# A change to a kernel

A Trainium2 kernel in Tile. Each change is traced through the code before it is run; then its result is given, and at the end why.

## The inputs

The reference program's inputs, by name, type and shape:

~~~text
L0_attn_embeddings: float32 [8, 256, 128]
L0_attn_Wq: float32 [16, 128, 8]
L0_attn_bq: float32 [16, 8]
L0_attn_Wk: float32 [16, 128, 8]
L0_attn_bk: float32 [16, 8]
L0_attn_Wv: float32 [16, 128, 8]
L0_attn_bv: float32 [16, 8]
L0_attn_Wo: float32 [128, 128]
L0_attn_bo: float32 [128]
L0_ffn_Wr: float32 [8, 128]
L0_ffn_br: float32 [8]
L0_ffn_W1: float32 [8, 512, 128]
L0_ffn_b1: float32 [8, 512]
L0_ffn_W2: float32 [8, 128, 512]
L0_ffn_b2: float32 [8, 128]
L0_ffn_gamma: float32 [128]
L0_ffn_beta: float32 [128]
L1_attn_miu_x: float32 [1, 1, 128]
L1_attn_lambda_: float32 [5, 1, 1, 128]
L1_attn_A_lora: float32 [128, 160]
L1_attn_B_lora: float32 [5, 32, 128]
L1_attn_td_miu: float32 [1, 1, 128]
L1_attn_td_A: float32 [128, 64]
L1_attn_td_B: float32 [64, 128]
L1_attn_u: float32 [2, 64]
L1_attn_Wr: float32 [128, 128]
L1_attn_Wk: float32 [128, 128]
L1_attn_Wv: float32 [128, 128]
L1_attn_Wg: float32 [128, 128]
L1_attn_Wo: float32 [128, 128]
L1_attn_gn_gamma: float32 [128]
L1_attn_gn_beta: float32 [128]
L1_ffn_theta: float32 [128, 128]
L1_ffn_phi: float32 [128, 128]
L1_ffn_theta_noise: float32 [128, 128]
L1_ffn_phi_noise: float32 [128, 128]
L2_attn_ln_gamma: float32 [128]
L2_attn_ln_beta: float32 [128]
L2_attn_w_qkv: float32 [128, 384]
L2_attn_b_qkv: float32 [384]
L2_attn_w_out: float32 [128, 128]
L2_attn_b_out: float32 [128]
L2_ffn_Wqkv: float32 [6, 128, 3072]
L2_ffn_q_scale: float32 [6, 64]
L2_ffn_k_scale: float32 [6, 64]
L2_ffn_Wo: float32 [6, 1024, 128]
L2_ffn_ln_g: float32 [6, 128]
L2_ffn_ln_b: float32 [6, 128]
L2_ffn_W1: float32 [6, 128, 682]
L2_ffn_b1: float32 [6, 682]
L2_ffn_W2: float32 [6, 341, 128]
L2_ffn_b2: float32 [6, 128]
L3_attn_Wqkv: float32 [128, 384]
L3_attn_Wout: float32 [128, 128]
L3_attn_bout: float32 [128]
L3_ffn_gate_kernel: float32 [128, 8]
L3_ffn_w0_kernel: float32 [8, 128, 256]
L3_ffn_w1_kernel: float32 [8, 128, 256]
L3_ffn_wo_kernel: float32 [8, 256, 128]
~~~

## The kernel

This version passes the check below. Parts that the changes do not touch are left out, as marked.

~~~python
import math
from collections import deque
from contextlib import ExitStack, contextmanager
from itertools import zip_longest
from types import SimpleNamespace
import numpy as np
import concourse.bass as bass
import concourse.tile as tile
from concourse import mybir
from concourse._compat import with_exitstack
F32 = mybir.dt.float32
BF16 = mybir.dt.bfloat16
AF = mybir.ActivationFunctionType
ALU = mybir.AluOpType
AX = mybir.AxisListType
PSUM = bass.MemoryType.PSUM
P = 128
B, S, D = 8, 256, 128
NB = 2
T = NB * S
NG = B // NB
NH = 16
DH = 8
E = 8
DEPTH = 6
L2H = 16
WIN = 32
INNER = 341
NEG = -float(2.0**100)
LNEG = -float(2.0**80)
SH = 20.0
N_STAGES = 12
LN_EXP = "natural_log_exp_and_others"
GE_CHUNKS = ((0, 128), (128, 128), (256, 85))
def _constants():
    f = np.float32
    p = np.arange(P)
    c = {}
    c["ident"] = np.eye(P, dtype=f)
    c["mean"] = np.full((P, P), 1.0 / P, f)
    c["ones"] = np.ones((P, P), f)
    c["iota"] = np.tile(np.arange(E, dtype=f), (P, 1))
    c["krow"] = (p % 32 == DH).astype(f)[:, None]
    c["eps"] = np.tile(
        np.array([1e-5, 2e-5, 2.0**-64, 0.5 * SH * math.log(2.0)], f), (P, 1)
    )
    blk = (p[:, None] // 64 == p[None, :] // 64).astype(f)
    c["blkm"] = blk / f(64)
    z = np.zeros((P, 32), f)
    z[:64, :16] = 1.0
    z[64:, 16:] = 1.0
    c["hsum"] = z
    z = np.zeros((P, 4), f)
    for n, r in enumerate((32, 96, 48, 112)):
        z[r, n] = 1.0
    c["hpick"] = z
    r = np.zeros((P, P), f)
    for m in range(P):
        if m % 2 == 0:
            r[m + 1, m] = -1.0
        else:
            r[m - 1, m] = 1.0
    c["rot2"] = r
    sel = np.zeros((P, 4, P), f)
    for g in range(4):
        for j in range(4):
            for d in range(DH):
                sel[DH * (4 * g + j) + d, g, 32 * j + d] = 1.0
    c["sel"] = sel.reshape(P, -1)
    lev = [np.eye(P, dtype=f)]
    for i in range(7):
        n = 2**i
        q = p // n
        lev.append(((q[:, None] % 2 == 0) & (q[None, :] == q[:, None] + 1)).astype(f))
    c["lev"] = np.concatenate(lev, 1)
    c["cq"] = np.where(p[None, :] > p[:, None], f(NEG), f(0))
    c["ck"] = np.where(p[:, None] > p[None, :], f(NEG), f(0))
    one9 = np.zeros((P, 32), f)
    one9[:, DH] = 1.0
    c["one9"] = one9
    i, key = np.arange(32), np.arange(64)
    ok = (key[None, :] >= i[:, None]) & (key[None, :] <= i[:, None] + WIN)
    m = np.zeros((2, 2, 32, 2, 64), f)
    m[:, 0] = np.where(ok, f(0), f(LNEG))[:, None, :]
    m[:, 1, :, 0, :WIN] = LNEG
    c["lmask"] = m.reshape(P, -1)
    m = np.zeros((2, 2, 32, 4, 32), f)
    m[:, 0] = np.eye(32, dtype=f)[:, None, :]
    m[:, 1, :, 0] = np.eye(32, dtype=f)
    c["lrow"] = m.reshape(P, -1)
    half = np.arange(0, 64, 2, dtype=f)
    inv_freq = f(1.0) / f(10000.0) ** (half / f(64))
    t = np.arange(S, dtype=f)
    fr = t[:, None] * inv_freq[None, :]
    fr = np.concatenate([fr, fr], -1).T
    base = (half + f(0.4 * 64)) / f(1.4 * 64)
    sc = base[None, :] ** ((t - f(S // 2)) / f(WIN // 2))[:, None]
    sc = np.concatenate([sc, sc], -1).T
    two = lambda a: np.concatenate([_partners(a.T).T] * 2, 0).astype(f)
    sgn = np.where(p[:64, None] < 32, f(-1), f(1))
    c["qcos"] = two(np.cos(fr) * sc * f(8.0))
    c["qsin"] = two(np.sin(fr) * sc * f(8.0) * sgn)
    c["kcos"] = two(np.cos(fr) * (f(1.0) / sc))
    c["ksin"] = two(np.sin(fr) * (f(1.0) / sc) * sgn)
    i = np.arange(DH // 2, dtype=f)
    th = np.power(f(10000.0), f(-2.0) * (i - f(1.0)) / f(DH))
    ang = t[:, None] * th[None, :]
    per = lambda a: np.tile(np.repeat(a.T, 2, axis=0), (NH, 1)).astype(f)
    c["rcos"] = per(np.cos(ang))
    c["rsin"] = per(np.sin(ang))
    groups = {
        "c1": ("ident", "mean", "ones", "iota", "krow", "eps"),
        "cs0": ("cq", "ck"),
        "cs1": ("lev", "blkm"),
        "cs2": ("hsum", "hpick", "lmask", "lrow", "qcos", "qsin", "kcos", "ksin"),
        "cs3": ("rot2", "sel", "ck", "one9", "rcos", "rsin"),
    }
    return {n: {k: c[k].astype(f) for k in ks} for n, ks in groups.items()}
def _pack(parts):
    at, n = {}, 0
    for k, v in parts.items():
        at[k] = (n, v.shape[1])
        n += v.shape[1]
    return np.ascontiguousarray(np.concatenate(list(parts.values()), axis=1)), at
def _partners(w):
    w = np.asarray(w)
    return w.reshape(w.shape[:-1] + (2, 32)).swapaxes(-1, -2).reshape(w.shape)
def _pad_heads(w):
    lead = w.shape[:-1]
    out = np.zeros(lead + (4, 4, 32), w.dtype)
    out[..., :DH] = w.reshape(lead + (4, 4, DH))
    return out.reshape(lead + (512,))
def _rows(a, n=P):
    out = np.zeros((n,) + a.shape[1:], a.dtype)
    out[: a.shape[0]] = a
    return out
def _layout(inp):
    g = {k: np.asarray(v) for k, v in inp.items()}
    col = lambda k: g[k].reshape(-1, 1)
    pv = {}
    for k in ("L0_attn_bo", "L0_ffn_gamma", "L0_ffn_beta"):
        pv[k] = col(k)
    pv["L0_ffn_b1"] = g["L0_ffn_b1"].reshape(E * 4, P).T
    for k in ("q", "k"):
        pv["L0_b" + k] = _pad_heads(g["L0_attn_b" + k].reshape(D)).reshape(4, P).T
    for k in ("miu_x", "td_miu", "u", "gn_gamma", "gn_beta"):
        pv["L1_" + k] = col("L1_attn_" + k)
    pv["L1_lambda"] = g["L1_attn_lambda_"].reshape(5, D).T
    for k in ("ln_gamma", "ln_beta", "b_out"):
        pv["L2_" + k] = col("L2_attn_" + k)
    bqkv = g["L2_attn_b_qkv"]
    pv["L2_bq"] = _pad_heads(bqkv[:D]).reshape(4, P).T
    pv["L2_bk"] = _pad_heads(bqkv[D : 2 * D]).reshape(4, P).T
    for i in range(DEPTH):
        for k in ("q_scale", "k_scale"):
            v = _partners(g["L2_ffn_" + k][i])
            pv[f"F{i}_{k}"] = np.concatenate([v, v])[:, None]
            v = v.reshape(32, 2)[:, ::-1].reshape(64)
            pv[f"F{i}_{k}_p"] = np.concatenate([v, v])[:, None]
        for k in ("ln_g", "ln_b", "b2"):
            pv[f"F{i}_{k}"] = g["L2_ffn_" + k][i][:, None]
        b1 = g["L2_ffn_b1"][i].reshape(2, INNER)
        b1 = np.concatenate([b1, np.zeros((2, 384 - INNER), b1.dtype)], 1)
        pv[f"F{i}_b1"] = b1.reshape(6, P).T
    pv["L3_bout"] = col("L3_attn_bout")
    pv["L0_wr"] = g["L0_ffn_Wr"].T
    pv["L3_wr"] = g["L3_ffn_gate_kernel"]
    rows = np.concatenate(
        [g["L0_ffn_br"].ravel(), g["L0_attn_bv"].ravel(), bqkv[2 * D :].ravel()]
    )[None, :]
    w0 = {
        "L0_wq": _pad_heads(g["L0_attn_Wq"].transpose(1, 0, 2).reshape(D, D)),
        "L0_wk": _pad_heads(g["L0_attn_Wk"].transpose(1, 0, 2).reshape(D, D)),
        "L0_wv": g["L0_attn_Wv"].transpose(1, 0, 2).reshape(D, D),
        "L0_wo": g["L0_attn_Wo"],
        "L0_b2": _rows(g["L0_ffn_b2"]),
# ... lines 177 to 207 left out
    a, at = {}, {}
# ... lines 209 to 219 left out
    a["f_w1"] = g["L2_ffn_W1"]
    w2p = np.zeros((DEPTH, 384, D), np.float32)
    w2p[:, :INNER] = g["L2_ffn_W2"]
    a["f_w2"] = w2p.reshape(DEPTH, 3, P, D).transpose(0, 2, 1, 3)
# ... lines 224 to 228 left out
class _Ordered:
    def __init__(self, net, engine):
        self.net, self.engine, self.last = net, engine, None
    @classmethod
    def core(cls, net, nc):
        names = ("vector", "scalar", "gpsimd", "tensor")
        return SimpleNamespace(sync=nc.sync, **{n: cls(net, getattr(nc, n)) for n in names})
    def __getattr__(self, name):
        f = getattr(self.engine, name)
        def call(*args, **kw):
            r = f(*args, **kw)
            if self.last is not None:
                self.net.behind(r.ins, self.last)
            self.last = r.ins
            return r
        return call
class _Net:
    def __init__(self, ctx, tc, ap, at):
        self.tc, self.nc, self.ap, self.at = tc, tc.nc, ap, at
        nc = tc.nc
        self.cp = ctx.enter_context(tc.tile_pool(name="cp", bufs=1))
        self.xp = ctx.enter_context(tc.tile_pool(name="xp", bufs=13))
        self.bd = ctx.enter_context(tc.tile_pool(name="bd", bufs=1))
        self.bank = ctx.enter_context(tc.tile_pool(name="bank", bufs=1, space=PSUM))
# ... lines 253 to 258 left out
        for i in range(NG):
            nc.sync.dma_start(self.x[i], ap["x"][:, T * i : T * (i + 1)])
            if i == 0:
                self.load(self.cp, "pv")
                self.load(self.cp, "w0_rows", src="rows")
    def load(self, pool, name, src=None):
        a = self.ap[src or name]
        t = pool.tile(list(a.shape), F32, name=f"sb_{name}", tag=f"sb_{name}")
        self.nc.sync.dma_start(t, a)
        self.src[name] = t
        return t
    def get(self, key, i=0, n=None):
        for group, at in self.at.items():
            if key in at and group in self.src:
                o, w = at[key]
                return self.src[group][:, o + i : o + (w if n is None else i + n)]
        raise KeyError(key)
    def ps(self, shape=(P, T)):
        if self.psp is None:
            return self.spare()
        return self.psp.tile([P, T], F32, tag="mm", name="mm")
    def work(self, tag, shape=(P, T), bufs=None):
        return self.wp.tile(list(shape), F32, tag=tag, name=tag, bufs=bufs)
    def mm(self, out, lhsT, rhs, start=True, stop=True):
        self.nc.tensor.matmul(out, lhsT=lhsT, rhs=rhs, start=start, stop=stop)
    def table(self, name):
        self.set, self.set_load = name, None
        if name is None:
            return
        self.set_load = self.nc.scalar.preload_act_table_set(name).ins
        for i in self.set_users:
            self.behind(self.set_load, i)
        self.set_users = [self.set_load]
    def behind(self, ins, first):
        self.tc.add_manual_dep(
            ins, first.name,
            mybir.DependencyInfo(mybir.DependencyClass.NoSync, mybir.DependencyReason.DATA),
            reason="activation tables",
        )
    @contextmanager
    def reading(self, name):
        old = self.set
        if old != name:
            self.table(name)
        yield
        if old != name:
            self.table(old)
    def act(self, out, in_, func, **kw):
        ins = self.nc.scalar.activation(out, in_, func, **kw).ins
        if self.set_load is not None:
            self.behind(ins, self.set_load)
        self.set_users.append(ins)
    def rsqrt(self, out, var_ps, eps, scale=1.0, shift=None, tile=None):
        lv = (tile or self.scratch)("lv")
        self.act(lv, var_ps, AF.Ln, bias=self.get("eps", eps, 1), scale=scale)
        bias = 0.0 if shift is None else self.get("eps", shift, 1)
        self.act(out, lv, AF.Exp, bias=bias, scale=-0.5)
    def scratch(self, tag, bufs=None):
        return self.bd.tile([P, T], F32, tag=tag, name=tag, bufs=bufs)
    def spare(self):
        return self.bank.tile([P, T], F32, tag="bank", name="bank")
    def bank1(self, name="acc"):
        return self.accp.tile([P, T], F32, tag="acc", name=name)
    def norm_parts(self, x, mean="mean", eps=0, gamma=None, beta=None, out=None, own=False,
                   bank=None):
        tile = self.work if own else self.scratch
        bank = bank or (self.ps if own else self.spare)
        m = bank()
        self.mm(m, self.get(mean), x)
# ... lines 328 to 342 left out
    def pump(self):
        while self.queue:
            try:
                return next(self.queue[0])
            except StopIteration:
                self.queue.popleft()
    def entered(self, g):
        while g not in self.inp:
            self.pump()
        return self.inp.pop(g)
    def finish(self, g, x):
        self.x[g] = x
        self.queue.append(self.enter(self.at_stage + 1, g))
    def enter(self, k, g):
        x0 = self.x[g]
        if k == len(self.todo):
            self.nc.sync.dma_start(self.ap["out"][:, T * g : T * (g + 1)], x0)
            return
        stage = self.todo[k]
# ... lines 362 to 367 left out
        if stage == 7:
            xo = yield from self.norm_parts(x0, out=self.scratch("t", bufs=2))
            u.base = self.new_x()
            self.nc.gpsimd.tensor_tensor(u.base, x0, xo, ALU.add)
            yield
            u.xn = yield from self.norm_parts(
# ... lines 374 to 379 left out
    def settle(self):
        while self.mid:
            self.pump()
    def new_x(self):
        return self.xp.tile([P, T], F32, tag="x", name="x")
    def router(self, xs, wr, br=None):
        nc = self.nc
        n = 4 * len(xs)
        lg = self.ps()[:, : n * E].rearrange("p (c e) -> p c e", e=E)
        for i, x in enumerate(xs):
            for c in range(4):
                to = lg[:, 4 * i + c, :]
# ... lines 392 to 398 left out
        def first_max(v, k):
# ... lines 400 to 407 left out
            f = self.work("r_f", (P, n))
            nc.vector.tensor_reduce(f, at2, AX.X, ALU.min)
            oh = self.work(f"r_oh{k}", sh)
            nc.vector.tensor_tensor(oh, at2, f.unsqueeze(2).to_broadcast([P, n, E]), ALU.is_equal)
# ... lines 412 to 435 left out
    def experts(self, route, hidden, second, first, last):
        nc = self.nc
        us, acc = {}, {}
        def prepare(g):
            u = us[g] = self.entered(g)
            u.rw = self.router([u.xn], *route)
        def second_layer(u, e, hs):
            o = self.accp.tile([P, T], F32, tag="acc", name="e_o")
            for m in range(4):
                mm = slice(P * m, P * (m + 1))
                for c, h in enumerate(hs):
                    self.mm(o[:, mm], h[:, mm], second(e, c), start=c == 0, stop=c == len(hs) - 1)
            if e == 0:
# ... lines 449 to 475 left out
    def turned(self, a):
        tp = self.spare()
        for m in range(4):
            mm = slice(P * m, P * (m + 1))
            self.nc.tensor.transpose(tp[:, mm], a[:, mm], self.get("ident"))
        return tp
    def ffn0(self):
        nc = self.nc
        self.table(LN_EXP)
        def hidden(u, e):
            hs = []
            for c in range(4):
                h_ps = self.ps()
                self.mm(h_ps, self.m0[e][0][:, P * c : P * (c + 1)], u.xn)
                h = self.work("e_h", bufs=18)
# ... lines 491 to 497 left out
        def first(u):
            tp, bp = self.ps(), self.ps()
            for m in range(4):
                mm = slice(P * m, P * (m + 1))
                nc.tensor.transpose(tp[:E, mm], u.rw[:, m, :], self.get("ident"))
            rt = self.work("r_t", (E, T))
            nc.vector.tensor_copy(rt, tp[:E, :])
            for m in range(4):
                mm = slice(P * m, P * (m + 1))
                self.mm(bp[:, mm], rt[:, mm], self.get("L0_b2")[:E, :])
            a = self.scratch("t", bufs=2)
            nc.scalar.copy(a, bp)
            return a
        def last(u, a):
            tp = self.turned(a)
            s = self.scratch("lv")
            self.nc.vector.tensor_tensor(s, u.xn, tp, ALU.add)
            yield
            y = yield from self.norm_parts(
                s, gamma=self.get("L0_ffn_gamma"), beta=self.get("L0_ffn_beta"),
                out=self.scratch("t", bufs=2))
            x = self.new_x()
            self.nc.vector.scalar_tensor_tensor(x, y, 0.5, u.base, ALU.mult, ALU.add)
            self.finish(u.i, x)
            yield
# ... lines 523 to 525 left out
    def ffn3(self):
        nc = self.nc
        self.table("silu_and_others")
        def hidden(u, e):
            hs = []
            for c in range(2):
                a_ps, b_ps = self.ps(), self.ps()
                w = self.m3[e][0]
                self.mm(a_ps, w[:, P * c : P * (c + 1)], u.xn)
# ... lines 535 to 541 left out
        def last(u, a):
            tp = self.turned(a)
            x = self.new_x()
            self.nc.vector.scalar_tensor_tensor(x, tp, 0.5, u.base, ALU.mult, ALU.add)
            self.finish(u.i, x)
            yield
# ... lines 548 to 550 left out
    def value_rows(self, ones=True):
        self.vbuf = [self.work(f"a_v{i}", (P, 4, NH, 32), bufs=1) for i in range(3)]
        self.n_vbuf = 0
        for v in self.vbuf:
            self.nc.gpsimd.memset(v, 0.0)
            if ones:
                self.nc.gpsimd.memset(v[:, :, :, DH : DH + 1], 1.0)
    def low_masks(self, names):
        self.low = {}
        for n in names:
            a = self.get(n)
            t = self.wp.tile([P, a.shape[-1]], BF16, name=f"low_{n}", tag=f"low_{n}", bufs=1)
            self.nc.vector.tensor_copy(t, a)
            self.low[n] = t
    def max_rows(self):
        self.mneg = [self.work(f"a_mneg{i}", (P, 4, P), bufs=1) for i in range(3)]
        for m in self.mneg:
            self.nc.gpsimd.memset(m, 0.0)
    def values(self, u, wv, bv):
        nc = self.nc
        v = u.v = self.vbuf[self.n_vbuf % 3]
        self.n_vbuf += 1
        vp = self.ps()
        for c in range(4):
            o = vp[:, P * c : P * (c + 1)]
            self.mm(o, u.xn[:, P * c : P * (c + 1)], wv, stop=bv is None)
            if bv is not None:
                self.mm(o, self.get("ones")[0:1, :], bv, start=False)
        nc.vector.tensor_copy(v[:, :, :, :DH], vp.rearrange("p (c h d) -> p c h d", c=4, h=NH))
    def scores(self, jobs):
# ... lines 581 to 594 left out
        for part in range(2):
            for st, a, c, b, heads, mask in jobs:
                half, at, c0, n = parts[mask][part]
                o = b * S
                for h, j in enumerate(heads):
                    r = slice(32 * j, 32 * j + 32)
                    self.nc.tensor.matmul(
# ... lines 602 to 604 left out
    def soft(self, st, n):
        e = self.work("a_e", (P, 2, T), bufs=6)
        self.act(e[:, :, :n], st[:, :, :n], AF.Exp, scale=1.0 / math.sqrt(DH))
        return e
    def weigh(self, q, b, causal):
        if b == 0:
            q.av = self.accp.tile([P, T], F32, tag="acc", name="av")
        for kc in range(2):
            n = P if causal and kc else S
            for j in range(4):
                e = q.e[b, j // 2]
                self.nc.tensor.matmul(
                    q.av[32 * j : 32 * j + 32, S * (b + 1) - n : S * (b + 1)],
                    lhsT=q.unit.v[:, 2 * b + kc, 4 * q.g + j, :],
                    rhs=e[:, j % 2, S * kc : S * kc + n], start=kc == 0, stop=kc == 1,
                    skip_group_check=True)
    def weighed(self, q):
        q.t = self.work("a_av")
        self.nc.vector.tensor_copy(q.t, q.av)
    def divide(self, q):
        nc = self.nc
        tp = self.ps()
        for c in range(4):
            cc = slice(P * c, P * (c + 1))
            nc.tensor.transpose(tp[:, cc], q.t[:, cc], self.get("ident"))
        tv = tp.rearrange("p (c j d) -> p c j d", c=4, j=4)
        rec = self.work("a_rec", (P, 4, 4))
        nc.vector.reciprocal(rec, tv[:, :, :, DH] if q.den is None else q.den)
# ... lines 633 to 637 left out
    def project_out(self, u, wo, bo):
        nc = self.nc
        tp = self.ps()
        for c in range(4):
            cc = slice(P * c, P * (c + 1))
            nc.tensor.transpose(tp[:, cc], u.ctx[:, cc], self.get("ident"))
        ct = self.work("a_ct")
        nc.vector.tensor_copy(ct, tp)
        yield
        o = self.ps()
        self.mm(o, wo, ct)
        x = self.new_x()
# ... lines 650 to 652 left out
    def softmax_quads(self, pre, bq, bk, causal):
# ... lines 654 to 657 left out
        def project(q):
            pp = self.two("pp")
            q.qk = self.work("a_qk", (P, 2, T), bufs=4)
            for n, (w, bias) in enumerate((("wq", bq), ("wk", bk1))):
                self.mm(pp[:, n, :], self.get(pre + w, P * q.g, P), q.unit.xn)
            for n, bias in enumerate((bq, bk1)):
                nc.scalar.activation(q.qk[:, n, :], pp[:, n, :], AF.Identity,
                                     bias=bias[:, q.g : q.g + 1])
            q.mg = self.mneg[q.n % 3]
            q.den = None
        def largest(q, st, b, p):
            at = slice(64 * p + DH, 64 * p + DH + 33, 32)
            if causal:
                for qc in range(2):
                    nc.vector.tensor_reduce(
                        q.mg[:, 2 * b + qc, at], st[:, :, S * qc : S * qc + P * (qc + 1)],
                        AX.X, ALU.max, negate=True)
            else:
                nc.vector.tensor_reduce(
                    q.mg[:, 2 * b : 2 * b + 2, at].rearrange("p c j -> p j c"),
                    st.rearrange("p j (c k) -> p j c k", c=2), AX.X, ALU.max, negate=True)
        def turn(q):
            tp = self.ps()
            for c in range(4):
                nc.tensor.transpose(tp[:, P * c : P * (c + 1)], q.mg[:, c, :], self.get("ident"))
            q.qa = self.work("a_qa")
            nc.vector.tensor_tensor(q.qa, q.qk[:, 0, :], tp, ALU.add)
        def pair(i, q1, q2):
            b, p = i // 2, i % 2
# ... lines 687 to 698 left out
            if q2:
                q2.e[b, 1 - p] = self.soft(s, count)
        def step(q0, q1, q2, q3, pieces, tail):
            if q0:
                project(q0)
            else:
                self.pump()
# ... lines 706 to 723 left out
    def rotated_quads(self):
        nc = self.nc
        def project(q):
# ... lines 727 to 732 left out
            ):
                pp = self.two("pp")
                for n, (w, rhs) in enumerate(parts):
                    self.mm(pp[:, n, :], w, rhs)
                t = self.work(name, (P, 2, T), bufs=3)
# ... lines 738 to 740 left out
        def pair(i, q1):
# ... lines 742 to 751 left out
            nc.vector.tensor_reduce(
                q1.den[:, 2 * b : 2 * b + 2, 2 - 2 * p : 4 - 2 * p].rearrange("p c j -> p j c"),
                e.rearrange("p j (c k) -> p j c k", c=2), AX.X, ALU.add)
        def step(q0, q1, q2, q3, pieces, tail):
            if q0:
                project(q0)
            else:
                self.pump()
# ... lines 760 to 784 left out
        def first_pieces(i):
            if i < NG:
                while i not in self.inp:
                    yield self.pump()
                u = self.entered(i)
                yield from before(u)
                qs.extend(SimpleNamespace(n=4 * i + g, unit=u, g=g, e={}) for g in range(4))
            yield None
            while True:
                yield self.pump()
        at = lambda t: qs[t] if 0 <= t < len(qs) else None
# ... lines 796 to 809 left out
    def attn0(self):
        def before(u):
            self.values(u, self.get("L0_wv"), self.src["w0_rows"][:, E : E + D])
            yield
        quads = lambda: self.softmax_quads("L0_", self.get("L0_bq"), self.get("L0_bk"), True)
        self.attention(quads, before, self.get("L0_wo"), self.get("L0_attn_bo"), 3)
    def attn2(self):
        def before(u):
            self.values(u, self.get("L2_wv"), self.src["w0_rows"][:, E + D : E + 2 * D])
            yield
        quads = lambda: self.softmax_quads("L2_", self.get("L2_bq"), self.get("L2_bk"), False)
        self.attention(quads, before, self.get("L2_wo"), self.get("L2_b_out"), 3)
    def attn3(self):
        def before(u):
# ... lines 824 to 827 left out
            for i in range(2):
                pp = self.ps()
                self.mm(pp, self.get("L3_wqk", D * i, D), u.xn)
                t = self.work("a_t")
                nc.vector.tensor_copy(t, pp)
                yield
                rp = self.ps()
                self.mm(rp, self.get("rot2"), t)
                seq = lambda a: a.rearrange("p (b s) -> p b s", b=NB)
                tab = lambda k: self.get(k).unsqueeze(1).to_broadcast([P, NB, S])
                y1, y2 = self.work("a_y1"), self.work("a_y2")
                nc.gpsimd.tensor_tensor(seq(y1), seq(t), tab("rcos"), ALU.mult)
                nc.vector.tensor_tensor(seq(y2), seq(rp), tab("rsin"), ALU.mult)
                y = self.work(f"a_rot{i}")
                nc.gpsimd.tensor_tensor(y, y1, y2, ALU.add)
                u.rot.append(y)
                yield
        self.attention(self.rotated_quads, before, self.get("L3_wo"), self.get("L3_bout"), 2)
    def angles(self):
# ... lines 847 to 850 left out
        for a, n, quarter in (("theta", "theta_n", 0.25), ("phi", "phi_n", 0.0)):
# ... lines 852 to 859 left out
            lim = float(np.nextafter(np.float32(math.pi), np.float32(0)))
            nc.vector.tensor_scalar(r, r, lim, -lim, ALU.min, ALU.max)
            y = self.cp.tile([P, D], F32, tag="s_" + a, name="s_" + a)
            with self.reading("trig_and_small"):
# ... lines 864 to 884 left out
    def pair_rows(self):
        self.pairs = [self.work(f"k_a{i}", (P, 8, P), bufs=1) for i in range(4)]
        self.n_pairs = 0
        for a in self.pairs:
            self.nc.gpsimd.memset(a, 0.0)
    def wkv_inputs(self, xn):
        nc = self.nc
        seq = lambda a: a.rearrange("p (b s) -> p b s", b=NB)
        u = SimpleNamespace()
        dx = self.work("k_dx")
        nc.gpsimd.tensor_tensor(
            seq(dx)[:, :, 1:], seq(xn)[:, :, : S - 1], seq(xn)[:, :, 1:], ALU.subtract)
        nc.vector.tensor_scalar(seq(dx)[:, :, 0:1], seq(xn)[:, :, 0:1], -1.0, None, ALU.mult)
# ... lines 898 to 900 left out
        for i, n in ((0, P), (P, 32)):
            pp = self.ps()
            self.mm(pp[:n, :], self.get("A", i, n), xm)
            t = self.work(f"k_lo{i}", (n, T))
# ... lines 905 to 907 left out
        for f in range(5):
            pp = self.ps()
            if f < 4:
                r = slice(32 * f, 32 * f + 32)
# ... lines 912 to 917 left out
            z = self.work("k_in", bufs=5)
            nc.gpsimd.tensor_tensor(z, y, xn, ALU.add)
            xs.append(z)
        xw, xk, xv, xr, xg = xs
        pp = self.ps()
        self.mm(pp[:64, :], self.get("tA"), xw)
        tw = self.work("k_tw", (64, T))
        self.act(tw, pp[:64, :], AF.Tanh)
        wp = self.ps()
        self.mm(wp, self.get("tB")[:64, :], tw)
        ew = self.work("k_ew")
# ... lines 929 to 932 left out
        for t, w, rhs in ((u.k, "Wk", xk), (u.r, "Wr", xr)):
            pp = self.ps()
            self.mm(pp, self.get(w), rhs)
            nc.vector.tensor_copy(t, pp)
        vp = self.ps()
        for c in range(4):
            cc = slice(P * c, P * (c + 1))
            self.mm(vp[:, cc], xv[:, cc], self.get("Wv"))
        u.v = self.work("k_v", bufs=4)
        nc.scalar.copy(u.v, vp)
        gp = self.ps()
        self.mm(gp, self.get("Wg"), xg)
        th = self.work("k_th")
# ... lines 946 to 949 left out
    def wkv_levels(self, u):
# ... lines 951 to 953 left out
        def level(keys, mask):
            pp = self.psp2.tile([P, 2, T], F32, tag="mm2", name="lev")
            for c in range(4):
                cc = slice(P * c, P * (c + 1))
                for h in range(2):
                    hs = slice(64 * h, 64 * h + 64)
                    self.mm(pp[:, h, cc], keys[hs, cc], u.r[hs, cc])
            m = self.get("lev", P * mask, P).bitcast(mybir.dt.int32)
            nc.vector.copy_predicated(
                u.a, m.unsqueeze(1).to_broadcast([P, 8, P]),
                pp.rearrange("p h (c t) -> p (h c) t", c=4))
# ... lines 965 to 969 left out
        for i in range(7):
# ... lines 971 to 974 left out
            nc.vector.tensor_tensor(half(u.r)[:, :, 1], half(u.r)[:, :, 1], by(0), ALU.mult)
            nc.gpsimd.tensor_tensor(half(u.k)[:, :, 0], half(u.k)[:, :, 0], by(1), ALU.mult)
            if i < 6:
                t2 = self.work(f"k_t{i}", (P, m))
                nc.gpsimd.tensor_tensor(t2, t[:, 0::2], t[:, 1::2], ALU.mult)
                t, n = t2, 2 * n
            yield
        pp = self.psp2.tile([P, 2, T], F32, tag="mm2", name="lev")
        for b in range(NB):
            for h in range(2):
                hs = slice(64 * h, 64 * h + 64)
# ... lines 986 to 988 left out
        nc.scalar.copy(u.x, pp[:, :, :S])
        yp = self.ps()
        for b in range(NB):
            for c in range(2):
                for h in range(2):
# ... lines 994 to 1001 left out
    def wkv_output(self, u):
        yn = yield from self.norm_parts(
            u.y, mean="blkm", eps=1, gamma=self.get("L1_gn_gamma"), beta=self.get("L1_gn_beta"),
            out=self.work("k_yn"), own=True)
        self.nc.vector.tensor_tensor(yn, yn, u.g, ALU.mult)
        yield
        o = self.ps()
        self.mm(o, self.get("Wo"), yn)
        x = self.new_x()
        self.nc.vector.scalar_tensor_tensor(x, o, 0.5, u.base, ALU.mult, ALU.add)
        self.finish(u.i, x)
    def rwkv(self):
        self.table("exp_and_others")
        us = []
        def inputs(i):
            e = self.entered(i)
            us.append(self.wkv_inputs(e.xn))
            us[i].i, us[i].base = i, e.base
        inputs(0)
        self.pair_rows()
        for i in range(NG):
            if i + 1 < NG:
                inputs(i + 1)
            if i % 2:
                for _ in zip_longest(*map(self.wkv_levels, us[i - 1 : i + 1])):
                    self.pump()
                    self.pump()
                out = zip_longest(*map(self.wkv_output, us[i - 1 : i + 1]))
                if i + 1 < NG:
                    self.queue.append(out)
                else:
                    self.table(LN_EXP)
                    for _ in out:
                        self.pump()
        self.table(None)
    def local_rows(self):
        gp = self.nc.gpsimd
        one = lambda n, i, shape: self.work(f"{n}{i}", shape, bufs=1)
        self.xs = [one("l_xs", i, (P, T)) for i in range(4)]
        for t in self.xs:
            gp.memset(t[64:, 0::S], 0.0)
        self.n_pad = 0
        self.rt = one("l_rt", 0, (P, T))
        gp.memset(self.rt, 0.0)
        self.low_masks(("lrow", "lmask"))
    def window_rows(self):
        gp = self.nc.gpsimd
        one = lambda n, i, shape: self.work(f"{n}{i}", shape, bufs=1)
        self.kp = [one("l_kp", i, (P, 2 * NB, WIN + S)) for i in range(1)]
        for t in self.kp:
            gp.memset(t[:, :, :WIN], 0.0)
        self.vs = [[one(n, i, (P, 4, 4, 65)) for n in ("l_v", "l_w")] for i in range(2)]
        for v, w in self.vs:
            gp.memset(w, 0.0)
            for t in (v, w):
                gp.memset(t[:, :, :, 64:], 1.0)
    def two(self, name):
        return self.psp2.tile([P, 2, T], F32, tag="mm2", name=name)
    def shifted(self, x):
        xs = self.xs[self.n_pad % len(self.xs)]
        self.n_pad += 1
        seq = lambda a: a.rearrange("p (b s) -> p b s", b=NB)
        self.nc.gpsimd.tensor_copy(xs[:64], x[:64])
        self.nc.scalar.copy(seq(xs)[64:, :, 1:], seq(x)[64:, :, : S - 1])
        return xs
    def local_tables(self, i):
        out = {}
        for k in ("kcos", "ksin", "qcos", "qsin"):
            t = self.work("l_" + k, (P, S), bufs=2)
            scale = self.get(f"F{i}_{k[0]}_scale" + ("_p" if k[1:] == "sin" else ""))
            self.nc.vector.tensor_scalar(t, self.get(k), scale, None, ALU.mult)
            out[k] = t.unsqueeze(1).to_broadcast([P, 4, S])
        return out
    def quad_project(self, q, n):
        nc = self.nc
        four = lambda a: a.rearrange("p j (b s) -> p (j b) s", b=NB)
        o = S if n == "k" else 0
        pp = self.two("pp")
        for j in range(2):
            self.mm(pp[:, j, :], q.w[:, o + P * j : o + P * (j + 1)], q.xs)
        sq = self.work("l_sq", (P, 2, T), bufs=3)
        nc.scalar.activation(sq, pp, AF.Square)
        y = self.work("l_y" + n, (P, 2, T), bufs=2)
        nc.vector.tensor_tensor(four(y), four(pp), q.tab[n + "cos"], ALU.mult)
        yr = self.work("l_yr", (P, 2, T), bufs=2)
        nc.vector.stream_shuffle(yr, pp, [i ^ 1 for i in range(32)])
        nc.gpsimd.tensor_tensor(four(yr), four(yr), q.tab[n + "sin"], ALU.mult)
        nc.gpsimd.tensor_tensor(y, y, yr, ALU.add)
        q.y[n], q.sq[n] = y, sq
    def quad_values(self, q):
        nc = self.nc
        vp = self.two("vp").rearrange("p a b -> p (a b)")
        for m in range(4):
            self.mm(vp[:, S * m : S * (m + 1)], q.xs[:, P * m : P * (m + 1)], q.w[:, 2 * S :])
        v, w = self.vs[q.n % 2]
        nc.scalar.copy(v.rearrange("p m h d -> p (m h) d")[:, :, :64],
                       vp.rearrange("p (n d) -> p n d", d=64))
        nc.sync.dma_start(w[32:], v[:96])
        nc.sync.dma_start(w[:32, 1::2], v[96:, 0::2])
        q.v = (w, v)
    def quad_norms(self, q):
        sp = self.ps()
        for s, (n, j) in enumerate((("k", 0), ("q", 0), ("k", 1), ("q", 1))):
            self.mm(sp[32 * s : 32 * s + 32, :], self.get("hsum"), q.sq[n][:, j, :])
        q.sums = sp
    def quad_roots(self, q):
        nc = self.nc
        q.rn = self.work("l_rn", bufs=2)
        self.rsqrt(q.rn, q.sums, 2, scale=2.0**SH, shift=3)
        for j in range(2):
            nc.sync.dma_start(self.rt[j::32], q.rn[64 * j : 64 * j + 32 : 8, :])
    def quad_pick(self, q):
        nc = self.nc
        tp = self.ps()[:, :16].rearrange("p (m r) -> p m r", r=4)
        for b in range(NB):
            for x in range(2):
                for c in range(2):
                    o = S * b + P * c + 64 * x
                    self.mm(tp[64 * c : 64 * c + 64, 2 * b + x, :], q.rn[:, o : o + 64], self.get("hpick"))
        q.rq = self.work("l_rq", (P, 16), bufs=2)
        nc.vector.tensor_scalar(
            q.rq.rearrange("p (r m) -> p r m", m=4), tp.rearrange("p m r -> p r m"), 1e12, None,
            ALU.min)
        q.rk = self.work("l_sq", (P, 2, T), bufs=3)
        for j in range(2):
            nc.vector.stream_shuffle(q.rk[:, j, :], self.rt, [j] * 32)
    def quad_keys(self, q):
        nc = self.nc
        q.kp = self.kp[q.n % len(self.kp)]
        nc.vector.scalar_tensor_tensor(
            q.kp[:, :, WIN:], q.rk.rearrange("p j (b s) -> p (j b) s", b=NB), 1e12,
            q.y["k"].rearrange("p j (b s) -> p (j b) s", b=NB), ALU.min, ALU.mult)
    def quad_scores(self, q):
        nc = self.nc
        sc = self.two("sc")
        for h in range(2):
            hs = slice(64 * h, 64 * h + 64)
            nc.tensor.matmul(
                sc[:, h, :].rearrange("p (n k) -> p n k", n=4), lhsT=self.low["lrow"][hs, :],
                rhs=self.low["lmask"][hs, :].unsqueeze(1).to_broadcast([64, 4, P]), start=True,
                stop=False, skip_group_check=True)
        for j in range(2):
            for b in range(NB):
                for x in range(2):
                    o = S * j + P * b + 64 * x
                    for jj in range(4):
                        w = 4 * (jj // 2) + 2 * x + jj % 2
                        for h in range(2):
                            hs = slice(64 * h, 64 * h + 64)
                            nc.tensor.matmul(
                                sc[32 * jj : 32 * jj + 32, h, o : o + 64],
                                lhsT=q.y["q"][hs, j, b * S + WIN * w : b * S + WIN * (w + 1)],
                                rhs=q.kp[hs, NB * j + b, WIN * w : WIN * w + 64],
                                start=False, stop=True, skip_group_check=True)
        sl = lambda a: a.rearrange("p (n k) -> p n k", k=64)
        bc = lambda a: a.unsqueeze(2).to_broadcast([P, 16, 64])
        sv = sl(sc.rearrange("p h n -> p (h n)"))
        mx = self.work("l_mx", (P, 16), bufs=2)
        nc.vector.tensor_reduce(mx, sv, AX.X, ALU.max)
        e = self.work("l_e", (P, 2 * T), bufs=2)
        nc.vector.tensor_tensor(sl(e), sv, bc(mx), ALU.subtract)
        nc.gpsimd.tensor_tensor(sl(e), sl(e), bc(q.rq), ALU.mult)
        q.e = e
    def quad_exp(self, q):
        self.act(q.e, q.e, AF.Exp)
    def quad_turn(self, q):
        nc = self.nc
        tp = self.two("et").rearrange("p a b -> p (a b)")
        for n in range(8):
            nc.tensor.transpose(tp[:, P * n : P * (n + 1)], q.e[:, P * n : P * (n + 1)],
                                self.get("ident"))
        q.at = self.work("l_at", (P, 2 * T), bufs=1)
        nc.scalar.copy(q.at, tp)
    def quad_weigh(self, q):
        nc = self.nc
        q.cx = []
        for j in range(2):
            cp = self.two("cx")[:, :, : 4 * 65].rearrange("p x (n d) -> p x n d", d=65)
            for b in range(NB):
                for h in range(2):
                    for jj in range(4):
                        for x in range(2):
                            ks = slice(64 * x, 64 * x + 64)
                            o = P * (4 * h + 2 * j + b) + 32 * jj
                            self.mm(cp[32 * jj : 32 * jj + 32, x, 2 * b + h, :],
                                    q.at[ks, o : o + 32],
                                    q.v[jj % 2][ks, 2 * b + jj // 2, 2 * j + h, :])
            rc = self.work("l_rc", (P, 2, 4), bufs=2)
            nc.vector.reciprocal(rc, cp[:, :, :, 64])
            cx = self.work("l_cx", (P, 2, 4, 64), bufs=4)
            nc.vector.tensor_tensor(cx, cp[:, :, :, :64],
                                    rc.unsqueeze(3).to_broadcast([P, 2, 4, 64]), ALU.mult)
            q.cx.append(cx)
    def quad_back(self, q):
        nc = self.nc
        tp = q.tp = self.two("ct")
        for j in range(2):
            to = tp[:, j, :].rearrange("p (b c x i) -> p b x c i", b=NB, c=2, x=2)
            for b in range(NB):
                for x in range(2):
                    nc.tensor.transpose(
                        to[:, b, x], q.cx[j][:, x, 2 * b : 2 * b + 2].rearrange("p h d -> p (h d)"),
                        self.get("ident"))
    def quad_done(self, q):
        ct = self.work("l_ct", (P, 2, T), bufs=5)
        self.nc.scalar.copy(ct, q.tp)
        q.unit.ct.append(ct)
    def local_rest(self, u):
        nc, i = self.nc, u.i
        acc = self.bank1("wo_acc")
        def project(cs):
            for c in cs:
                self.mm(acc, u.w["wo"][:, c, :], u.ct[c // 2][:, c % 2, :], start=c == 0, stop=c == 7)
        project(range(3))
        yield False
        project(range(3, 6))
        yield False
        yield False
        project(range(6, 8))
        u.x1 = self.new_x()
        nc.vector.tensor_tensor(u.x1, acc, self.ys[u.g], ALU.add)
        xs = self.shifted(u.x1)
        yield False
# ... lines 1225 to 1237 left out
        def second(m):
            f = GE_CHUNKS[m][1]
            self.mm(o, u.w["w2"][:f, m, :], ags[m][:f, :], start=m == 0, stop=m == 2)
        def first(m):
            f, w = GE_CHUNKS[m]
            pp = self.two("ge")
            self.mm(pp[:w, 0, :], u.w["w1"][:, INNER + f : INNER + f + w], u.hn)
            self.mm(pp[:w, 1, :], u.w["w1"][:, f : f + w], u.hn)
            gl = self.work("l_gl", bufs=2)
            self.act(gl[:w, :], pp[:w, 0, :], AF.Gelu, bias=self.get(f"F{i}_b1", 3 + m, 1)[:w, :])
            ag = self.work("l_ag", bufs=2)
            nc.vector.scalar_tensor_tensor(ag[:w, :], pp[:w, 1, :],
                                           self.get(f"F{i}_b1", m, 1)[:w, :], gl[:w, :],
                                           ALU.add, ALU.mult)
            ags.append(ag)
# ... lines 1253 to 1264 left out
        self.ys[u.g] = x2
        if i == DEPTH - 1:
            z = self.new_x()
            nc.vector.scalar_tensor_tensor(z, x2, 0.5, self.x[u.g], ALU.mult, ALU.add)
            self.finish(u.g, z)
        yield False
    def layer_weight(self, name, i):
        a = self.ap["f_" + name][i]
        t = self.fw.tile(list(a.shape), F32, tag=name, name=name)
        self.nc.sync.dma_start(t, a)
        return t
    def quad_weights(self, i, c):
        w = self.fw.tile([P, 3 * S], F32, tag="wqkv", name="wqkv", bufs=5)
        self.nc.sync.dma_start(w, self.ap["f_wqkv"][i, c])
        return w
    def quads(self):
        ws = [self.quad_weights(0, c) for c in range(4)]
        n = 0
        def inputs(i, g):
            if i == 0:
                self.ys[g] = self.entered(g).xn
            return self.shifted(self.ys[g])
        ahead = inputs(0, 0)
        for i in range(DEPTH):
            tab = self.local_tables(i)
            shared, nxt = {}, []
            for g in range(NG):
                xs = ahead
                u = SimpleNamespace(i=i, g=g, ct=[], w=shared)
                for c in range(4):
                    q = SimpleNamespace(n=n, unit=u, xs=xs, w=ws[c], tab=tab, y={}, sq={},
                                        last=c == 3)
                    n += 1
                    yield q
                    if c == 2 and (g < NG - 1 or i < DEPTH - 1):
                        ahead = inputs(i + (g == NG - 1), (g + 1) % NG)
                    for name, at in (("wo", (0, 2)), ("w1", (1, 0)), ("w2", (1, 1))):
                        if (g, c) == at:
                            shared[name] = self.layer_weight(name, i)
                    if g == NG - 1 and i + 1 < DEPTH:
                        nxt.append(self.quad_weights(i + 1, c))
            ws = nxt
    def piece(self, pieces, pump=False):
        if not next(pieces, False) and pump:
            self.pump()
    def ffn2(self):
        real = self.nc
        self.nc = nc = _Ordered.core(self, real)
        self.table(LN_EXP)
        self.ys = [None] * NG
        gen = self.quads()
        q1 = q2 = q3 = None
        pieces, left = iter(()), 0
        while True:
            q0 = next(gen, None)
            if not (q0 or q1 or q2 or q3 or left):
                break
            left = max(left - 1, 0)
            if q3 and q3.last:
                pieces, left = self.local_rest(q3.unit), 4
            if q1:
                self.quad_pick(q1)
            if q1:
                self.quad_keys(q1)
            if q0:
                self.quad_project(q0, "k")
                if not q0.n:
                    self.window_rows()
            if q2:
                self.quad_exp(q2)
            if q0:
                self.quad_project(q0, "q")
            self.piece(pieces)
            if q2:
                self.quad_turn(q2)
            if q0:
                self.quad_norms(q0)
            if q3:
                self.quad_back(q3)
                self.quad_done(q3)
            if q0:
                self.quad_roots(q0)
            if q2:
                self.quad_weigh(q2)
            self.piece(pieces, True)
            self.piece(pieces)
            if q1:
                self.quad_scores(q1)
            if q0:
                self.quad_values(q0)
            self.piece(pieces, True)
            q1, q2, q3 = q0, q1, q2
        self.nc = real
    def weights0(self, pool):
        nc, ap = self.nc, self.ap
        self.m0 = []
        for e in range(E):
            t = pool.tile([P, 2 * T], F32, tag=f"m0_{e}", name="m0")
            w1, w2 = t[:, :T], t[:, T:].rearrange("p (c d) -> p c d", c=4)
            nc.sync.dma_start(w1, ap["m0_w1"][e])
            nc.sync.dma_start(w2, ap["m0_w2"][e])
            self.m0.append((w1, w2))
    def weights3(self, pool):
        nc, ap = self.nc, self.ap
        self.m3 = []
        for hf in range(2):
            t = pool.tile([P, 6, T], F32, tag=f"m3_{hf}", name="m3")
            es = slice(4 * hf, 4 * hf + 4)
            nc.sync.dma_start(t[:, :4, :], ap["m3_w"][:, es, :])
            wo = t[:, 4:, :].rearrange("p a (b c d) -> p (a b) c d", b=2, c=2)
            nc.sync.dma_start(wo, ap["m3_wo"][:, es, :, :])
            self.m3 += [(t[:, e, :], wo[:, e, :, :]) for e in range(4)]
    def scope(self, st, name, bufs=2, mm=5, acc=2, mm2=0):
        tc = self.tc
        self.wp = st.enter_context(tc.tile_pool(name=f"w_{name}", bufs=bufs))
        self.psp = None
        if mm:
            self.psp = st.enter_context(tc.tile_pool(name=f"p_{name}", bufs=mm, space=PSUM))
        if acc:
            self.accp = st.enter_context(tc.tile_pool(name=f"a_{name}", bufs=acc, space=PSUM))
        if mm2:
            self.psp2 = st.enter_context(tc.tile_pool(name=f"q_{name}", bufs=mm2, space=PSUM))
    def run(self, stages):
        tc = self.tc
        self.todo = [i for i in range(N_STAGES) if i in stages]
        def moe0(st):
            self.scope(st, "m0")
            self.ffn0()
        def att0(st):
            self.scope(st, "a0", mm=0, acc=1, mm2=3)
            self.value_rows()
            self.max_rows()
            self.low_masks(("ident", "cq", "ck"))
            self.attn0()
        def rwkv(st):
            self.scope(st, "k1", mm=3, acc=0, mm2=2)
            self.rwkv()
        def local(st):
            self.scope(st, "l2", bufs=1, mm=0, acc=1, mm2=3)
            self.fw = st.enter_context(tc.tile_pool(name="fw", bufs=1))
            self.local_rows()
            self.ffn2()
        def att2(st):
            self.scope(st, "a2", mm=0, acc=1, mm2=3)
            self.value_rows()
            self.max_rows()
            self.attn2()
        def moe3(st):
            self.scope(st, "m3")
            self.ffn3()
        def att3(st):
            self.scope(st, "a3", mm=0, acc=1, mm2=3)
            self.value_rows(ones=False)
            self.low_masks(("ident", "ck"))
            self.attn3()
# ... lines 1420 to 1424 left out
        elif 3 in self.todo or 5 in self.todo:
            self.queue.append(self.angles())
        def block(first):
            for k, i in enumerate(self.todo):
                if first <= i < first + 3 and makers[i]:
                    self.at_stage = k
                    with ExitStack() as st:
                        makers[i](st)
        with tc.tile_pool(name="b6", bufs=1) as p6:
            with tc.tile_pool(name="b3", bufs=1) as p3:
                with tc.tile_pool(name="b0", bufs=1) as p0:
# ... lines 1436 to 1438 left out
                    for n in ("wt", "w1", "cs1"):
                        self.load(p3, n)
                    for n in ("w2", "cs2"):
                        self.load(p6, n)
                    block(0)
# ... lines 1444 to 1446 left out
        with tc.tile_pool(name="b9", bufs=1) as p9:
# ... lines 1448 to 1454 left out
def build(ctx: ExitStack, tc: tile.TileContext, ap, at, stages=tuple(range(N_STAGES))):
    _Net(ctx, tc, ap, at).run(stages)
def kernel(**inputs):
    import concourse.bacc as bacc
    from concourse.bass_utils import run_bass_kernel_spmd
    arrays, at = _layout(inputs)
    nc = bacc.Bacc("TRN2", target_bir_lowering=False, num_devices=1)
    ap = {
        k: nc.dram_tensor(f"in_{k}", a.shape, mybir.dt.from_np(a.dtype), kind="ExternalInput").ap()
        for k, a in arrays.items()
    }
    ap["out"] = nc.dram_tensor("out_x", (D, B * S), F32, kind="ExternalOutput").ap()
# ... lines 1467 to 1471 left out
~~~

## The check

Each version is built for the chip and then run in the instruction-level simulator with its race detector on. The run must end, and the outputs must be finite and agree with the reference within bounds. A version can fail by a data race, a semaphore race, a deadlock, NaN or inf, wrong values, a read of memory that it has not written, or a refusal by the build. The simulator fills memory that was never written with NaN and refuses most reads of bytes that still belong to an earlier tile. Tile gives a tile its slot at its first write; tiles of one tag take their slots in the order in which the code first writes them, while other ready work may be reordered; a deadlock over slots is found when the kernel is built.

## Change 1, to the kernel above

~~~diff
--- before.py
+++ after.py
@@ -50,10 +50,6 @@
     z[:64, :16] = 1.0
     z[64:, 16:] = 1.0
     c["hsum"] = z
-    z = np.zeros((P, 4), f)
-    for n, r in enumerate((32, 96, 48, 112)):
-        z[r, n] = 1.0
-    c["hpick"] = z
     r = np.zeros((P, P), f)
     for m in range(P):
         if m % 2 == 0:
@@ -112,7 +108,7 @@
         "c1": ("ident", "mean", "ones", "iota", "krow", "eps"),
         "cs0": ("cq", "ck"),
         "cs1": ("lev", "blkm"),
-        "cs2": ("hsum", "hpick", "lmask", "lrow", "qcos", "qsin", "kcos", "ksin"),
+        "cs2": ("hsum", "lmask", "lrow", "qcos", "qsin", "kcos", "ksin"),
         "cs3": ("rot2", "sel", "ck", "one9", "rcos", "rsin"),
     }
     return {n: {k: c[k].astype(f) for k in ks} for n, ks in groups.items()}
@@ -1072,7 +1068,7 @@
             self.nc.vector.tensor_scalar(t, self.get(k), scale, None, ALU.mult)
             out[k] = t.unsqueeze(1).to_broadcast([P, 4, S])
         return out
-    def quad_project(self, q, n):
+    def quad_project(self, q, n, q1=None):
         nc = self.nc
         four = lambda a: a.rearrange("p j (b s) -> p (j b) s", b=NB)
         o = S if n == "k" else 0
@@ -1083,6 +1079,8 @@
         nc.scalar.activation(sq, pp, AF.Square)
         y = self.work("l_y" + n, (P, 2, T), bufs=2)
         nc.vector.tensor_tensor(four(y), four(pp), q.tab[n + "cos"], ALU.mult)
+        if q1:
+            self.quad_keys(q1)
         yr = self.work("l_yr", (P, 2, T), bufs=2)
         nc.vector.stream_shuffle(yr, pp, [i ^ 1 for i in range(32)])
         nc.gpsimd.tensor_tensor(four(yr), four(yr), q.tab[n + "sin"], ALU.mult)
@@ -1109,27 +1107,22 @@
         q.rn = self.work("l_rn", bufs=2)
         self.rsqrt(q.rn, q.sums, 2, scale=2.0**SH, shift=3)
         for j in range(2):
-            nc.sync.dma_start(self.rt[j::32], q.rn[64 * j : 64 * j + 32 : 8, :])
-    def quad_pick(self, q):
-        nc = self.nc
-        tp = self.ps()[:, :16].rearrange("p (m r) -> p m r", r=4)
-        for b in range(NB):
-            for x in range(2):
-                for c in range(2):
-                    o = S * b + P * c + 64 * x
-                    self.mm(tp[64 * c : 64 * c + 64, 2 * b + x, :], q.rn[:, o : o + 64], self.get("hpick"))
-        q.rq = self.work("l_rq", (P, 16), bufs=2)
-        nc.vector.tensor_scalar(
-            q.rq.rearrange("p (r m) -> p r m", m=4), tp.rearrange("p m r -> p r m"), 1e12, None,
-            ALU.min)
-        q.rk = self.work("l_sq", (P, 2, T), bufs=3)
-        for j in range(2):
-            nc.vector.stream_shuffle(q.rk[:, j, :], self.rt, [j] * 32)
+            for k in range(2):
+                at = 64 * j + 32 * k
+                nc.sync.dma_start(self.rt[2 * k + j :: 32], q.rn[at : at + 32 : 8, :])
+    def quad_spread(self, q):
+        nc = self.nc
+        q.r = {}
+        for k, n in ((1, "q"), (0, "k")):
+            r = q.r[n] = self.work("l_sq", (P, 2, T), bufs=3)
+            for j in range(2):
+                nc.vector.stream_shuffle(r[:, j, :], self.rt, [2 * k + j] * 32)
+        nc.gpsimd.scalar_tensor_tensor(q.y["q"], q.r["q"], 1e12, q.y["q"], ALU.min, ALU.mult)
     def quad_keys(self, q):
         nc = self.nc
         q.kp = self.kp[q.n % len(self.kp)]
         nc.vector.scalar_tensor_tensor(
-            q.kp[:, :, WIN:], q.rk.rearrange("p j (b s) -> p (j b) s", b=NB), 1e12,
+            q.kp[:, :, WIN:], q.r["k"].rearrange("p j (b s) -> p (j b) s", b=NB), 1e12,
             q.y["k"].rearrange("p j (b s) -> p (j b) s", b=NB), ALU.min, ALU.mult)
     def quad_scores(self, q):
         nc = self.nc
@@ -1160,7 +1153,6 @@
         nc.vector.tensor_reduce(mx, sv, AX.X, ALU.max)
         e = self.work("l_e", (P, 2 * T), bufs=2)
         nc.vector.tensor_tensor(sl(e), sv, bc(mx), ALU.subtract)
-        nc.gpsimd.tensor_tensor(sl(e), sl(e), bc(q.rq), ALU.mult)
         q.e = e
     def quad_exp(self, q):
         self.act(q.e, q.e, AF.Exp)
@@ -1323,11 +1315,12 @@
             if q3 and q3.last:
                 pieces, left = self.local_rest(q3.unit), 4
             if q1:
-                self.quad_pick(q1)
-            if q1:
+                self.quad_spread(q1)
+            if q0:
+                self.quad_project(q0, "k", q1)
+            elif q1:
                 self.quad_keys(q1)
             if q0:
-                self.quad_project(q0, "k")
                 if not q0.n:
                     self.window_rows()
             if q2:
~~~

### Trace

1. The hunks, in order.
   - `_constants` drops `hpick`, and group `cs2` drops its name (4 columns fewer).
   - `quad_project` gains `q1=None` and calls `quad_keys(q1)` between the cosine multiply and the `l_yr` shuffle.
   - `quad_roots` issues four row DMAs into `self.rt` instead of two.
   - `quad_pick` (one `bank` PSUM tile, `l_rq`, one `l_sq`) becomes `quad_spread` (two `l_sq` tiles, four shuffles, one gpsimd `scalar_tensor_tensor` in place on `q.y["q"]`).
   - `quad_keys` reads `q.r["k"]`.
   - `quad_scores` loses the gpsimd multiply by `q.rq`.
   - `ffn2` calls `quad_spread(q1)`, then `quad_project(q0, "k", q1)`, or `quad_keys(q1)` alone when q0 is gone.

2. Names. Does anything printed still read `hpick`, `q.rq` or `q.rk`? `get("hpick")` stood only in `quad_pick`, `q.rq` in `quad_pick` and `quad_scores`, and `q.rk` in `quad_pick` and `quad_keys`; all are gone or renamed. `_pack` computes offsets from the dictionary it receives, so losing four columns shifts the later constants consistently. Part of `_layout` is left out. In `quad_scores`, `bc` is still used, for `mx`.

3. Rows of `rt`. `quad_norms` puts s=0 (k, j0) at rows 0..31, s=1 (q, j0) at 32..63, s=2 (k, j1) at 64..95 and s=3 (q, j1) at 96..127. Within each block `hsum` gives columns 0..15 to partitions 0..63 and columns 16..31 to partitions 64..127.
   - j=0, k=0: at=0, source rows 0, 8, 16, 24, to `rt` rows 0, 32, 64, 96.
   - j=0, k=1: at=32, source rows 32, 40, 48, 56, to rows 2, 34, 66, 98.
   - j=1, k=0: at=64, source rows 64..88, to rows 1, 33, 65, 97.
   - j=1, k=1: at=96, source rows 96..120, to rows 3, 35, 67, 99.
   Each side has four rows, and all are in bounds. Quadrants 0 and 1 receive head half 0, and 2 and 3 receive half 1, which matches data partitions 0..63 and 64..127.

4. Does the spread read the matching rows? `for k, n in ((1, "q"), (0, "k"))` with mask `[2 * k + j] * 32` reads row 2 (q, j0), row 3 (q, j1), row 0 (k, j0) and row 1 (k, j1) of each quadrant. These are the rows just written. The other rows of `rt` were set by `gp.memset(self.rt, 0.0)`, so the full shuffle input is initialised.

5. Ordering around `rt`. Iteration n writes it by DMA in `quad_roots(q0)`, iteration n+1 reads it in `quad_spread(q1)`, and that iteration's later `quad_roots` overwrites it. The Trainium skill says a dependent DMA or reader needs the completion semaphore, not queue position. Here `rt` is a pool tile accessed through named slices, so Tile derives the read-after-write and write-after-read waits. The four DMAs write disjoint rows, so their mutual order does not alter bytes.

6. Tag `l_sq`, `bufs=3`, now gets four tiles per steady iteration where it had three. Can a slot be demanded while its owner still waits on a later instruction? Call the slots A, B, C, and suppose them released in the order in which the code first writes the tiles.
   - n=0: sq_k A, sq_q B; both are read by `quad_norms`.
   - n=1: r_q C; r_k A (sq_k(0) was released by the norms of iteration 0); sq_k B (sq_q(0) released likewise); sq_q C, which needs r_q(0) released. Its last reader is the gpsimd multiply at the end of `quad_spread`, written earlier.
   - n=2: r_q takes A from r_k(0), whose reader is `quad_keys` inside the k projection of iteration 1. r_k takes B from sq_k(1), read by the norms. sq_k takes C from sq_q(1). sq_q takes A from r_q(1).
   From then on the final reader of the tile three back always precedes the request in code. In particular r_k's reader sits in `quad_project(q0, "k", q1)`, before sq_q and the next r_q.

7. Could the `_Ordered` edges turn those waits into a cycle? ScalarE's sq_q(n) waits for the gpsimd multiply. That waits for the r_q shuffles and `y["q"]` of n-1, whose gpsimd add is in the previous iteration. The Vector shuffles wait for the `rt` DMAs, which wait for the previous `rsqrt` on ScalarE. All of these point backwards in program order. In the k projection, the inserted keys op precedes the shuffle that reads `pp`; does keys need anything that needs `pp` released? It needs r_k, `y["k"]` and the single `kp`, last read by the previous iteration's `quad_scores`, which precedes this projection's matmuls on TensorE. No cycle appears.

8. Tags `l_yk` and `l_yq`, two slots each. With keys moved, `y["k"]` of n-1 is read after `y["k"]` of n is written: exactly two are live. The next one is first written after that keys op. `y["q"]` of n-1 remains live to `quad_scores(q1)` while q0's is written: two again. The in-place multiply allocates nothing.

9. First use and tail. At q0.n=0, q1 is None, so keys is not run, and `window_rows` afterwards creates `kp` and clears its window. At n=1 keys writes columns `WIN:`. After the last q0, the first iteration without q0 takes `elif q1`, so the last quad gets its keys exactly once. Its earlier `y["q"]` projection passes the default `q1=None`, so no duplicate call occurs.

10. Arithmetic. Previously exp received (s - max) * rq, with k already normalised. Now q is multiplied by min(rq, 1e12) before the dot product. The factor depends on query position and head only, and `r["q"]` has the same `(P, 2, T)` order as `y["q"]`. The rotation pairs entries of one head and one position, so a common factor commutes with it. The unmasked values therefore agree up to rounding. Is the mask still effective without its rq factor? It contributes -2^80, far beyond a normalised score, so exp gives 0. Each query has unmasked keys from 32 to its own position, even with the first window masked, so no row sums to zero. rn is capped by the 2^-64 bias near 2^42 and then by 1e12; it is finite.

11. Engine legality. The shuffles have SBUF input and output over 128 partitions, in the form used before. The new `nc.gpsimd.scalar_tensor_tensor` takes `r["q"]`, an immediate 1e12 and `y["q"]`, all fp32 SBUF, so the PSUM prohibition is not touched. Each Q7 core reads and writes its own 16 partitions, and Tile orders the preceding Pool add. Whether this particular op exists on GpSimd the Trainium skill does not say. The printed gpsimd calls are only `tensor_tensor`, `tensor_copy` and `memset`. This point stays open. Vector ops with two SBUF inputs all start at partition 0.

12. PSUM and SBUF space. The `bank` tag loses one user, leaving `q.sums` read by Ln. `l_rq` (two slots of 64 bytes) and `hpick` are removed, and `l_sq` keeps three slots. Nothing grows.

13. Weighing. Row mapping, slot rotation, first and last trips and the algebra all close. The riskiest new access is the fourth `l_sq` tile on three slots; it is closed by the in-place multiply and the keys call standing before the later requests. The remaining doubt is the build's acceptance of the gpsimd op. The forecast is a pass, with refusal as the alternative.

Verdict before the run: it passes the check (chance of passing: 80 in 100).

### Result

The version was refused by the build.

~~~text
ValueError: I-6708: Engine Pool is invalid for TensorScalarPtr instruction. Must be DVE. A scalar_tensor_tensor runs only on the Vector engine (DVE), and the compiler refuses the program. Use nc.vector.scalar_tensor_tensor
  line 1399, in local: self.ffn2()
  line 1318, in ffn2: self.quad_spread(q1)
  line 1120, in quad_spread: nc.gpsimd.scalar_tensor_tensor(q.y["q"], q.r["q"], 1e12, q.y["q"], ALU.min, ALU.mult)
  line 235, in call: r = f(*args, **kw)
~~~

## Trying a fix

Step 11 left this point open. The build refuses `nc.gpsimd.scalar_tensor_tensor` in `quad_spread` as `TensorScalarPtr` on Pool, and requires DVE. The repair must keep the 1e12 cap and the in-place product; the Vector form does both in one instruction. No other printed Pool call uses this op.

~~~diff
--- before.py
+++ after.py
@@ -1118,5 +1118,5 @@
             for j in range(2):
                 nc.vector.stream_shuffle(r[:, j, :], self.rt, [2 * k + j] * 32)
-        nc.gpsimd.scalar_tensor_tensor(q.y["q"], q.r["q"], 1e12, q.y["q"], ALU.min, ALU.mult)
+        nc.vector.scalar_tensor_tensor(q.y["q"], q.r["q"], 1e12, q.y["q"], ALU.min, ALU.mult)
     def quad_keys(self, q):
         nc = self.nc
~~~

Operands, shapes and arithmetic stay the same, and `quad_keys` already runs this op on Vector. The multiply now follows the four shuffles in Vector order and waits for the Pool add into `y["q"]` of the previous iteration, so it adds no backward wait. It still releases `r["q"]` before the `l_sq` of the q projection needs the slot. The refusal stopped the build at the first spread, so a later slot or ordering fault could still show; the trace makes that unlikely. Chance of passing: 87 in 100.

The patched version passed the check.

The run confirms that the refusal is gone and that no slot, ordering or value fault stood behind it in the check; the patched version was not run on a chip. The patch cures the fault, for the check, and keeps the clamp, the in-place product and the spread. It gives up the Pool engine for this multiply, so later Vector work is queued behind it.

## Why change 1 failed

An instruction must be one that the engine it is issued on accepts, and for `scalar_tensor_tensor` the builder tests this when the call is made, whatever the operands are. That rule comes from the message. Before the change nothing here broke it: `quad_keys` issued its `scalar_tensor_tensor` on `nc.vector`, and the Pool multiply in `quad_scores` was a plain `tensor_tensor`.

On a chip. The build refuses this version, so no program exists and nothing reaches a chip.

The trace in hindsight. The forecast before the first run was wrong. Step 11 reached the exact op and left its legality open, and step 13 still put a pass at 80. What step 11 did check, fp32 SBUF operands and an immediate, settles memory access, not whether the engine takes the instruction.

The printed code held a hint: every other printed `scalar_tensor_tensor`, in `quad_keys`, `last`, `wkv_output` and the rest, is issued on `nc.vector`. That is evidence, not proof; the builder's rule settles it.

Step 12 was too narrow where it leaves only `q.sums` on the `bank` tag: `norm_parts` also takes its bank from `spare()` by default, through work that `pump` advances in this scope. The count of four `l_sq` tiles in step 6 and the row mapping of steps 3 and 4 agree with the code. The patched version, with the multiply on Vector, still releases `r["q"]` before the q projection asks for its slot, and it passed.

To carry over. When a change issues an op on an engine on which the kernel has not issued it before, check that the engine accepts that very instruction: `scalar_tensor_tensor` is refused on Pool and builds on `nc.vector`.
